# A change to a kernel

A Trainium2 kernel in raw Bass. Each change is traced through the code before it is run; then its result is given, and at the end why.

## The inputs

From the reference program:

~~~python
kernel_name = 'mk_adaln_ffn_d1_seqx_r8_032b1b'
_drawn_inputs = setup_inputs
def setup_inputs(seed: int=0):
    np.random.seed(seed)
    _w = jnp.asarray
    def _rec_inputs():
        import jax
        import jax.numpy as jnp
        _rk = jax.random.key(seed)
        x = -8.015e-05 + 0.9999 * jax.random.normal(jax.random.fold_in(_rk, 1), (64, 32, 256), jnp.float32)
        _lenS = 32 - jax.random.randint(jax.random.fold_in(_rk, 7), (64,), 0, max(1, 32 // 4) + 1, jnp.int32)
        _lenS2 = 32 - jax.random.randint(jax.random.fold_in(_rk, 8), (64,), 0, max(1, 32 // 4) + 1, jnp.int32)
        cond_1024 = 0.00191187 + 0.999416 * jax.random.normal(jax.random.fold_in(_rk, 11), (64, 128), jnp.float32)
        return (x, cond_1024)
    x, cond_1024 = _rec_inputs()
    def _L0_cond_setup():
        import jax, jax.numpy as jnp
        import numpy as np
        B, N, V_DIM, Q_DIM = (32, 100, 256, 128)
        key = jax.random.key(seed)
        k1, k2, k3, k4 = jax.random.split(key, 4)
        v = jax.random.normal(k1, (B, N, V_DIM), dtype=jnp.float32)
        q = jax.random.normal(k2, (B, Q_DIM), dtype=jnp.float32)
        W3 = jax.random.normal(k3, (Q_DIM, V_DIM), dtype=jnp.float32) * (1.0 / np.sqrt(Q_DIM))
        b3 = jnp.zeros((V_DIM,), dtype=jnp.float32)
        W2 = jax.random.normal(k4, (V_DIM, V_DIM), dtype=jnp.float32) * (1.0 / np.sqrt(V_DIM))
        b2 = jnp.zeros((V_DIM,), dtype=jnp.float32)
        return {'v': v, 'q': q, 'W3': W3, 'b3': b3, 'W2': W2, 'b2': b2}
    _L0_cond_all = _L0_cond_setup()
    _L0_cond_in = {k: v for k, v in _L0_cond_all.items() if k in ('W3', 'b3', 'W2', 'b2')}
    del _L0_cond_all
    def _L0_ffn_setup():
        import jax, jax.numpy as jnp
        import numpy as np
        from jax import lax
        H = 256
        I = 176
        E = 16
        TOP_K = 6
        IS = 2 * I
        def _swiglu(x, w13_, w2_):
            gu = x @ w13_.T
            g, u = jnp.split(gu, 2, axis=-1)
            return jax.nn.silu(g) * u @ w2_.T
        key = jax.random.key(seed)
        ks = jax.random.split(key, 6)
        return {'hidden_states': jax.random.normal(ks[0], (1, 256, H), jnp.float32), 'gate_w': jax.random.normal(ks[1], (E, H), jnp.float32) * 0.02, 'w13': jax.random.normal(ks[2], (E, 2 * I, H), jnp.float32) * 0.02, 'w2': jax.random.normal(ks[3], (E, H, I), jnp.float32) * 0.02, 'sw13': jax.random.normal(ks[4], (2 * IS, H), jnp.float32) * 0.02, 'sw2': jax.random.normal(ks[5], (H, IS), jnp.float32) * 0.02}
    _L0_ffn_all = _L0_ffn_setup()
    _L0_ffn_in = {k: v for k, v in _L0_ffn_all.items() if k in ('gate_w', 'w13', 'w2', 'sw13', 'sw2')}
    del _L0_ffn_all
    return {'x': x, 'cond_1024': cond_1024, 'L0_cond_W3': _L0_cond_in['W3'], 'L0_cond_b3': _L0_cond_in['b3'], 'L0_cond_W2': _L0_cond_in['W2'], 'L0_cond_b2': _L0_cond_in['b2'], 'L0_ffn_gate_w': _L0_ffn_in['gate_w'], 'L0_ffn_w13': _L0_ffn_in['w13'], 'L0_ffn_w2': _L0_ffn_in['w2'], 'L0_ffn_sw13': _L0_ffn_in['sw13'], 'L0_ffn_sw2': _L0_ffn_in['sw2']}
def setup_inputs(seed=0):
    import zlib
    import numpy as np
    out = dict(_drawn_inputs(seed))
    spreads = {'L0_cond_b3': (0.0, 0.1), 'L0_cond_b2': (0.0, 0.8)}
    factors = {}
    for name, (base, spread) in spreads.items():
        noise = np.random.default_rng([zlib.crc32(name.encode()), seed]).standard_normal(out[name].shape)
        drawn = base * np.exp(spread * noise) if base else spread * noise
        out[name] = jnp.asarray(drawn.astype(out[name].dtype))
    for name, factor in factors.items():
        out[name] = (out[name] * factor).astype(out[name].dtype)
    return out
~~~

## The kernel

This version passes the check below. Parts that the changes do not touch are left out, as marked.

~~~python
from contextlib import ExitStack
import concourse.bass as bass
from concourse import mybir
from concourse.alu_op_type import AluOpType as ALU
P = 128
F32 = mybir.dt.float32
F32R = mybir.dt.float32r
BF16 = mybir.dt.bfloat16
F16 = mybir.dt.float16
I32 = mybir.dt.int32
U32 = mybir.dt.uint32
ACT = mybir.ActivationFunctionType
AX = mybir.AxisListType
RING = 4
LAG = 6
AHEAD = 3
def reuse(eng, sem, value):
    if not (isinstance(value, int) and value <= 0):
        eng.wait_ge(sem, value)
def adaln_moe_ffn(nc, x_rows, xT, qT, w3, b3, w2c, b2, gateT, w13T, w2T, sw13T, sw2T,
                  ident, tri, ones, iota_e, iota_h, iota_p, token1, out, top_k):
    T, H = x_rows.shape
    KC = H // P
    B = qT.shape[1]
    N = T // B
    E = gateT.shape[2]
    I2 = w13T.shape[3]
    I = I2 // 2
    IC = I // KC
    SJ = sw2T.shape[1]
    GT = 512
    NG = T // GT
    BG = GT // N
    TG = GT // P
    TT = T // P
    TK = TT * top_k
# ... lines 37 to 47 stand in the diff
            return ctx.enter_context(nc.sbuf_tensor(name, shape, dt))
        def sem(name):
            return ctx.enter_context(nc.semaphore(name))
        w13_hi = sb("w13_hi", [P, E, KC, I2], F32R)
        w13_lo = sb("w13_lo", [P, E, KC, I2], F32R)
        w2_hi = sb("w2_hi", [IC, E, KC, H], F32R)
# ... lines 54 to 60 stand in the diff
        sil, hid_e = sil_h[:, 0:2], sil_h[:, 2:4]
        a_hi = sb("a_hi", [IC, 2, KC * P], F32R)
        a_lo = sb("a_lo", [IC, 2, KC * P], F32R)
        y_sb = sb("y_sb", [P, RING, H])
        gidx = sb("gather_index", [P, RING], U32)
        sidx = sb("scatter_index", [P, RING], U32)
# ... lines 67 to 74 stand in the diff
            at[0] = a + n
            return arena[:, a:a + n]
        x_g = [carve(KC * GT).rearrange("p (k n) -> p k n", k=KC) for _ in range(2)]
        w2c_sb = carve(KC * H).rearrange("p (k n) -> p k n", k=KC)
        assert at[0] <= R_END
        act_f = carve(2 * GT, 0).rearrange("p (b n) -> p b n", b=2)
        sel = carve(SEL)
        OH = HALF * P // 2
        OH2 = HALF * NT
        lo1 = [sel[:, b * (OH + OH2):][:, 0:OH].bitcast(F16).rearrange("p (m n) -> p m n", m=HALF) for b in range(2)]
        hi1 = [sel[:, b * (OH + OH2) + OH:][:, 0:OH2].bitcast(F16).rearrange("p (m v n) -> p m v n", m=HALF, v=2)
               for b in range(2)]
        early = [carve(KC * GT) for _ in range(EARLY)]
# ... lines 88 to 100 stand in the diff
        shifted = r_words(0, TE).rearrange("p (t e) -> p t e", e=E)
        expd = r_words(TE, TE).rearrange("p (t e) -> p t e", e=E)
        score = r_words(2 * TE, TE).rearrange("p (t e) -> p t e", e=E)
        slot_te = r_words(0, TE).rearrange("p (t e) -> p t e", e=E)
        top = r_words(3 * TE, TT * 8).rearrange("p (t k) -> p t k", k=8)
        topi = r_words(3 * TE + TT * 8, TT * 8).bitcast(U32).rearrange("p (t k) -> p t k", k=8)
        w_tok = sb("w_tok", [P, TT, top_k])
# ... lines 108 to 114 stand in the diff
        esm = sb("esm", [P, 6, E])
        esi = sb("esi", [P, 2, E], I32)
        te_p = sb("te_p", [P, 1])
        te = sb("te", [1, NT + 2 * RING], I32)
        idx_f = r_words(TE, 2 * NT).rearrange("p (v n) -> p v n", v=2)
        idx_t = r_words(2 * TE, 2 * NT).rearrange("p (v n) -> p v n", v=2)
# ... lines 121 to 126 stand in the diff
        iota_e_sb = sb("iota_e_sb", [P, E])
        iota_h_sb = sb("iota_h_sb", [P, P], F16)
        iota_p_sb = sb("iota_p_sb", [P, 1])
        token1_sb = sb("token1_sb", [P, TT])
        q_sb = sb("q_sb", [P, B])
        w3_sb = sil_h[:, 0:2].rearrange("p a n -> p (a n)")[:, 0:H]
        vsum = sil_h[:, 2:4].rearrange("p a n -> p (a n)")[:, 0:2 * KC * BG].rearrange("p (b k n) -> p b k n", b=2, k=KC)
        qemb = sb("qemb", [P, KC, B])
        b3_sb = sb("b3_sb", [P, KC])
# ... lines 136 to 142 stand in the diff
        ps_h, ps_y = [h_y[:, 0], h_y[:, 1]], [h_y[:, 2], h_y[:, 3]]
        ps_rank, ps_logit, ps_idx = ps_h[0], ps_h[1], ps_h[1]
        s_q = sem("q_loaded")
        s_c1 = sem("w2c_gate_loaded")
        s_c2 = sem("constants_loaded")
        s_sw = sem("shared_weights_loaded")
        s_xin = [sem(f"x_group_loaded{g}") for g in range(NG)]
        s_raw = [sem(f"raw_weights_loaded{i}") for i in range(RAWN)]
# ... lines 151 to 155 left out
        s_cond = sem("cond_in_psum")
        s_hid = sem("hid_ready")
        s_gate = sem("logits_in_psum")
        s_tr = sem("hid_transposed")
        s_row = sem("hid_rows_ready")
        s_rowst = sem("hid_rows_stored")
        s_late = sem("late_hid_stored")
        s_v = sem("vector_step")
# ... lines 164 to 172 left out
        s_idx = sem("indices_ready")
        s_zero = sem("zeros_set")
        s_sgu = sem("shared_gate_up_in_psum")
# ... lines 176 to 182 stand in the diff
        s_xgin = [sem(f"x_gathered{i}") for i in range(RING)]
        s_t1 = sem("x_transposed")
        s_xhi = sem("x_hi_ready")
# ... lines 186 to 188 left out
        s_h = sem("h_ready")
        s_t2 = sem("h_transposed")
        s_ahi = sem("a_hi_ready")
        s_alo = sem("a_lo_ready")
        s_yps = sem("y_in_psum")
        s_yout = sem("y_ready")
# ... lines 195 to 204 stand in the diff
            for q in rounds[:1]:
                args = (begin(q),) if begin else ()
                for r in range(RING):
                    body(q * RING + r, r, q, *args)
            with eng.Fori(1, NT // RING) as q:
# ... lines 210 to 212 left out
            for q in rounds[NT // RING:]:
# ... lines 214 to 218 left out
        PIECES = [(e, part, k) for e in range(E) for part in range(2) for k in range(KC)]
        def raw_piece(n):
            e, part, k = PIECES[n]
            r = n % RAWN
            return raw[:, r, 0:I2] if part == 0 else raw[0:IC, r, 0:H]
        def split_piece(w13, w2, n):
            e, part, k = PIECES[n]
            return w13[:, e, k] if part == 0 else w2[:, e, k]
        @block.sync
        def _(sp):
            sp.dma_start(q_sb[:, :], qT).then_inc(s_q, 16)
            sp.dma_start(w3_sb, w3).then_inc(s_q, 16)
            sp.dma_start(b3_sb[:, :], b3).then_inc(s_q, 16)
            sp.dma_start(x_g[0], xT[:, :, 0:GT]).then_inc(s_xin[0], 16)
            sp.dma_start(w2c_sb, w2c).then_inc(s_c1, 16)
            sp.dma_start(b2_sb[:, :], b2).then_inc(s_c1, 16)
            sp.dma_start(x_g[1], xT[:, :, GT:2 * GT]).then_inc(s_xin[1], 16)
            sp.dma_start(gate_sb[:, :, :], gateT).then_inc(s_c1, 16)
            for dst, src in ((ident_sb, ident), (tri_sb, tri), (ones_sb, ones), (iota_e_sb, iota_e),
                             (iota_h_sb, iota_h), (iota_p_sb, iota_p), (token1_sb, token1)):
                sp.dma_start(dst[:, :], src).then_inc(s_c2, 16)
            def load_raw(n):
                if n >= RAWN:
                    sp.wait_ge(s_wlo, n - RAWN + 1)
                e, part, k = PIECES[n]
                sp.dma_start(raw_piece(n), (w13T if part == 0 else w2T)[e, k]).then_inc(s_raw[n % RAWN], 16)
            n = 0
            while n < RAWN:
                load_raw(n)
                n += 1
            sp.dma_start(sw13[:, :, :, :], sw13T).then_inc(s_sw, 16)
            sp.dma_start(sw2[:, :, :], sw2T).then_inc(s_sw, 16)
            for g in range(NG):
                if g + 2 < NG:
                    sp.wait_ge(s_cond, g + 1)
                    sp.dma_start(x_g[g % 2], xT[:, :, (g + 2) * GT:(g + 3) * GT]).then_inc(s_xin[g + 2], 16)
                for _ in range(3 if g else 4):
                    load_raw(n)
                    n += 1
                if g >= EARLY:
# ... lines 259 to 304 stand in the diff
                pool.wait_ge(s_whi, n + 1)
# ... lines 306 to 312 stand in the diff
                    pool.sem_inc(s_carry, 1)
                    nc.gpsimd.indirect_dma_start(
                        out=xg[:, r, :], out_offset=None, in_=hid_dram,
                        in_offset=bass.IndirectOffsetOnAxis(ap=gidx[:, r:r + 1], axis=0),
                        bounds_check=T - 1, oob_is_err=True).then_inc(s_xgin[r], 16)
# ... lines 318 to 331 stand in the diff
                step(s, s % RING, s // RING)
            for r in range(RING):
                pool.wait_ge(s_scat[r], 16 * (NT // RING))
        def shared_act(n):
            return (act_f if n < EARLY * SJ else act_l)[:, n % 2]
        SHIFTED = 3 * NG + 2
        @block.scalar
        def _(act):
            split = [0]
            def split_hi(count):
                for _ in range(count):
                    n = split[0]
                    if n < len(PIECES):
                        act.wait_ge(s_raw[n % RAWN], 16 * (n // RAWN + 1))
                        nc.scalar.activation(split_piece(w13_hi, w2_hi, n), raw_piece(n), ACT.Copy).then_inc(s_whi, 1)
                        split[0] += 1
# ... lines 348 to 351 left out
            def to_rows(g):
                if g:
                    act.wait_ge(s_rowst, 16 * g)
                for i in range(TG):
                    act.wait_ge(s_tr, g * TG + i + 1)
                    nc.scalar.activation(rows4[:, i], ps_x[i % 2][:, 0:H], ACT.Copy).then_inc(s_row, 1)
            split_hi(2)
            act.wait_ge(s_c1, 16 * 3)
            for g in range(NG):
                act.wait_ge(s_cond, g + 1)
                bank = ps_gu if g % 2 == 0 else ps_y
                for m in range(KC):
                    nc.scalar.activation(hid[g][:, m], bank[m], ACT.Relu, bias=b2_sb[:, m:m + 1]).then_inc(s_hid, 1)
                split_hi(3)
                if g:
                    to_rows(g - 1)
            to_rows(NG - 1)
            def shared_silu(n):
                act.wait_ge(s_sgu, n + 1)
                reuse(act, s_sdown, n - 1)
                nc.scalar.activation(shared_act(n), gu_x[:, 2 * (n % 2)], ACT.Silu).then_inc(s_ssil, 1)
            act.wait_ge(s_v, SHIFTED)
            nc.scalar.activation(expd, shifted, ACT.Exp).then_inc(s_exp, 1)
            split_hi(4)
            for n in range(EARLY * SJ):
                shared_silu(n)
                split_hi(6)
            split_hi(len(PIECES))
            def step(s, r, q):
# ... lines 381 to 383 left out
                if live(s - 1):
                    act.wait_ge(s_gu, s + 1)
                    nc.scalar.activation(sil[:, (r - 1) % 2], ps_gu[(r - 1) % 2][:, 0:I], ACT.Silu).then_inc(s_sil, 1)
# ... lines 387 to 389 left out
            act.sem_inc(s_sil, 1)
            act.sem_inc(s_ahi, 2)
            steps(act, step, NT + 3)
            for n in range(EARLY * SJ, NG * SJ):
                shared_silu(n)
        @block.vector
        def _(dve):
            count = [0]
            def chain(ins):
                count[0] += 1
                ins.then_inc(s_v, 1)
                dve.wait_ge(s_v, count[0])
            nc.vector.memset(zeros_h[:, :], 0.0)
            nc.vector.memset(te[:, :], 0).then_inc(s_zero, 1)
            nc.vector.memset(mask[:, TT, :], 0.0).then_inc(s_zero, 1)
            for g in range(NG):
                dve.wait_ge(s_xin[g], 16)
                x4 = x_g[g % 2].rearrange("p k (b n) -> p k b n", n=N)
                chain(nc.vector.tensor_reduce(vsum[:, g % 2], x4, AX.X, ALU.add))
                for k in range(KC):
                    last = nc.vector.scalar_tensor_tensor(
                        x4[:, k], x4[:, k], float(N), vsum[:, g % 2, k, :].unsqueeze(2).to_broadcast([P, BG, N]),
                        ALU.mult, ALU.add)
                chain(last)
                if g == 0:
                    dve.wait_ge(s_qemb, 1)
                for k in range(KC):
                    last = nc.vector.tensor_tensor(
                        x4[:, k], x4[:, k],
                        qemb[:, k, g * BG:(g + 1) * BG].unsqueeze(2).to_broadcast([P, BG, N]), ALU.mult)
                last.then_inc(s_z, 1)
                count[0] += 1
                nc.vector.sem_inc(s_v, 1)
# ... lines 423 to 426 left out
            dve.wait_ge(s_gate, NG)
            dve.wait_ge(s_rowst, 16 * NG)
            dve.wait_ge(s_c2, 16 * 7)
# ... lines 430 to 441 left out
            chain(last)
            chain(nc.vector.tensor_copy(eidx[:, :].rearrange("p (t k) -> p t k", k=top_k), topi[:, :, 0:top_k]))
            sel_v = sel.rearrange("p (j e) -> p j e", e=E)
            chain(nc.vector.tensor_tensor(sel_v, eidx[:, :].unsqueeze(2).to_broadcast([P, TK, E]),
                                          iota_e_sb[:, :].unsqueeze(1).to_broadcast([P, TK, E]), ALU.is_equal))
            sel4 = sel.rearrange("p (t k e) -> p t k e", k=top_k, e=E)
            with nc.allow_low_precision("a mask of zeros and ones"):
                nc.vector.tensor_reduce(mask[:, 0:TT, :], sel.rearrange("p (t k e) -> p t e k", k=top_k, e=E),
                                        AX.X, ALU.add).then_inc(s_mask, 1)
            chain(nc.vector.tensor_reduce(esum, top[:, :, 0:top_k], AX.X, ALU.add))
            chain(nc.vector.tensor_scalar_add(rmax, esum, 1e-20))
# ... lines 453 to 468 stand in the diff
            chain(nc.vector.tensor_scalar(esi[:, 0, :], ps_rank[:, TE:TE + E], float(P - 1), None, ALU.add))
            chain(nc.vector.tensor_scalar(esi[:, 1, :], esi[:, 0, :], 7, None, ALU.arith_shift_right))
            nc.vector.memset(zero, 0.0)
            chain(nc.vector.tensor_copy(tiles, esi[:, 1, :]))
            chain(nc.vector.tensor_tensor_scan(ends, tiles, zero, 0.0, ALU.add, ALU.add))
            chain(nc.vector.tensor_tensor(begin, ends, tiles, ALU.subtract))
            chain(nc.vector.tensor_scalar(begin, begin, float(P), None, ALU.mult))
            chain(nc.vector.tensor_tensor(slot_te, ps_rank[:, 0:TE].rearrange("p (t e) -> p t e", e=E),
                                          begin.unsqueeze(1).to_broadcast([P, TT, E]), ALU.add))
            chain(nc.vector.tensor_scalar(le, ends, iota_p_sb[:, 0:1], None, ALU.is_le))
            chain(nc.vector.tensor_reduce(te_p[:, :], le, AX.X, ALU.add))
            nc.vector.tensor_scalar_min(te_p[:, :], te_p[:, :], float(E - 1)).then_inc(s_tep, 1)
            for k in range(top_k):
# ... lines 482 to 487 stand in the diff
            chain(nc.vector.tensor_scalar(slot_i[:, 1, :], slot_i[:, 0, :], 7, None, ALU.arith_shift_right))
            chain(nc.vector.tensor_copy(slot_hi[:, :], slot_i[:, 1, :]))
            chain(nc.vector.memset(hi1[0][:, 0, 1, :], 0.0))
            dve.wait_ge(s_teps, 1)
            nc.vector.tensor_copy(te[:, 3:3 + NT], ps_rank[0:1, 0:NT]).then_inc(s_te, 1)
            shared_mul(1)
            def one_hots(t):
                for half in range(2):
                    reuse(dve, s_idxmm, 2 * t + half - 1)
                    for m in range(HALF):
                        k = half * HALF + m
                        j = t * top_k + k
                        col = slice(j, j + 1) if isinstance(t, int) else bass.ds(j, 1)
# ... lines 501 to 503 left out
                        if k:
                            last = nc.vector.tensor_scalar(hi1[half][:, m, 1, :], iota_h_sb[:, 0:NT], slot_hi[:, col],
                                                           float(k), ALU.is_equal, ALU.mult)
                        last = nc.vector.tensor_scalar(lo1[half][:, m, :], iota_h_sb[:, :], slot_lo[:, col],
                                                       None, ALU.is_equal)
                    last.then_inc(s_oh, 1)
            one_hots(0)
            with dve.Fori(1, TG) as t:
                one_hots(t)
            shared_mul(2)
            for g in range(1, NG):
                with dve.Fori(g * TG, (g + 1) * TG) as t:
                    one_hots(t)
# ... lines 517 to 532 stand in the diff
            dve.wait_ge(s_late, 16 * (NG - EARLY))
            for s in range(AHEAD):
                gather_index(s, s)
# ... lines 536 to 545 stand in the diff
                    gather_index(s + AHEAD, (r + AHEAD) % RING)
# ... lines 547 to 553 stand in the diff
                                            ALU.subtract).then_inc(s_alo, 1)
                if live(s - 3):
                    rt = (r - 3) % RING
                    reuse(dve, s_scat[rt], 16 * (q + (r - 3) // RING))
                    t = s - 3
                    col = slice(t, t + 1) if isinstance(t, int) else bass.ds(t, 1)
                    nc.vector.tensor_copy(sidx[:, rt:rt + 1], s_all[:, col])
                    dve.wait_ge(s_yps, s + 1)
                    nc.vector.tensor_copy(y_sb[:, rt], ps_y[rt % 2][:, 0:H]).then_inc(s_yout, 1)
            dve.sem_inc(s_xlo, 1)
            dve.sem_inc(s_h, 2)
            dve.sem_inc(s_alo, 3)
            dve.sem_inc(s_yout, LAG)
            for s in range(2 * RING):
                step(s, s % RING, s // RING)
            with dve.Fori(2, NT // RING - 1) as q:
                for r in range(RING):
# ... lines 571 to 607 stand in the diff
            for k in range(KC):
                last = nc.tensor.matmul(ps_h[0][:, k * B:(k + 1) * B], w3_sb[:, k * P:(k + 1) * P], q_sb[:, :],
                                        start=True, stop=True)
            last.then_inc(s_qps, 1)
            pe.wait_ge(s_c1, 16 * 3)
            pe.wait_ge(s_c2, 16 * 7)
            def transpose(dst, src):
                return nc.tensor.matmul(dst, src, ident_sb[:, :], is_transpose=True, start=True, stop=True)
            def logits_and_rows(g):
                pe.wait_ge(s_hid, (g + 1) * KC)
                for i in range(TG):
                    c = (g * TG + i) * E
                    for k in range(KC):
                        last = nc.tensor.matmul(ps_logit[:, c:c + E], hid[g][:, k, i * P:(i + 1) * P], gate_sb[:, k],
                                                start=(k == 0), stop=(k == KC - 1))
                last.then_inc(s_gate, 1)
                for i in range(TG):
                    reuse(pe, s_row, g * TG + i - 1)
                    for k in range(KC):
                        last = transpose(ps_x[i % 2][:, k * P:(k + 1) * P], hid[g][:, k, i * P:(i + 1) * P])
                    last.then_inc(s_tr, 1)
            for g in range(NG):
                pe.wait_ge(s_z, g + 1)
                reuse(pe, s_hid, (g - 1) * KC)
                bank = ps_gu if g % 2 == 0 else ps_y
                for m in range(KC):
                    for k in range(KC):
                        last = nc.tensor.matmul(bank[m], w2c_sb[:, k, m * P:(m + 1) * P], x_g[g % 2][:, k],
                                                start=(k == 0), stop=(k == KC - 1))
                last.then_inc(s_cond, 1)
                if g:
                    logits_and_rows(g - 1)
            logits_and_rows(NG - 1)
            def shared_gu(n):
                g, j = n // SJ, n % SJ
                h = hid[g] if g < EARLY else hid_l[g - EARLY]
                if n == 0:
                    pe.wait_ge(s_sw, 32)
                    pe.wait_ge(s_row, NG * TG)
                reuse(pe, s_smul, n - 1)
# ... lines 648 to 651 left out
                last.then_inc(s_sgu, 1)
            def shared_down(n):
                g, j = n // SJ, n % SJ
                pe.wait_ge(s_smul, n + 1)
                if g and g < EARLY:
                    pe.wait_ge(s_base, 2 * g)
                for i in range(TG):
                    bank = h_y[:, (2 if g < EARLY else 2 * (g - EARLY)) + i // 2]
                    last = nc.tensor.matmul(bank[:, (i % 2) * H:(i % 2 + 1) * H],
                                            shared_act(n)[:, i * P:(i + 1) * P], sw2[:, j],
                                            start=(j == 0 and i % 2 == 0), stop=(j == SJ - 1), skip_group_check=True)
                last.then_inc(s_sdown, 1)
            def place(t):
                for half in range(2):
                    pe.wait_ge(s_oh, 2 * t + (half + 1))
                    for m in range(HALF):
                        last = nc.tensor.matmul(ps_idx[:, 0:2 * NT], lo1[half][:, m], hi1[half][:, m],
# ... lines 669 to 675 stand in the diff
            pe.wait_ge(s_zero, 2)
            nc.tensor.matmul(ps_rank[:, 0:TE + E], tri_sb[:, :], mask[:, :, :], start=True, stop=False)
            for t in range(TT):
                n = TT - t
                last = nc.tensor.matmul(ps_rank[:, (t + 1) * E:TE + E], ones_sb[:, :],
                                        mask[:, t, :].unsqueeze(1).to_broadcast([P, n, E]),
                                        start=False, stop=(t == TT - 1))
# ... lines 683 to 686 left out
            nc.tensor.matmul(ps_rank[0:1, 0:P], te_p[:, :], ident_sb[:, :], start=True, stop=True).then_inc(s_teps, 1)
# ... lines 688 to 705 left out
            pe.wait_ge(s_wlo, len(PIECES))
            pe.wait_ge(s_base, 2 * EARLY)
            pe.wait_ge(s_smul, EARLY * SJ)
# ... lines 709 to 713 left out
            def step(s, r, q, tile_expert):
# ... lines 715 to 730 left out
                if live(s - 2):
                    b = r % 2
                    pe.wait_ge(s_h, s + 1)
# ... lines 734 to 747 left out
            pe.sem_inc(s_gu, 1)
            pe.sem_inc(s_t2, 2)
            pe.sem_inc(s_yps, 3)
            steps(pe, step, NT + 3, experts)
            pe.wait_ge(s_hl, 16 * (NG - EARLY))
            pe.wait_ge(s_yout, LAG + NT)
# ... lines 754 to 759 left out
def kernel(**inputs):
# ... lines 761 to 766 left out
    B, N, H = x.shape
    T, KC = B * N, H // P
    w13, w2, sw13, sw2 = (a["L0_ffn_" + n] for n in ("w13", "w2", "sw13", "sw2"))
    E, I2 = w13.shape[:2]
    I = I2 // 2
    IS = sw13.shape[0] // 2
    SJ = -(-IS // P)
    TT = T // P
# ... lines 775 to 781 left out
    ins = {
# ... lines 783 to 797 left out
        "iota_e": np.tile(ar(E, dtype=np.float32), (P, 1)),
        "iota_h": np.tile(ar(P).astype(np.float16), (P, 1)),
# ... lines 800 to 802 left out
    ins = {k: np.ascontiguousarray(v) for k, v in ins.items()}
# ... lines 804 to 806 left out
    adaln_moe_ffn(nc, top_k=6, **aps)
    r = run_bass_kernel_spmd(nc, [ins], core_ids=[0])
    return r.results[0][_OUT].reshape(B, N, H)
~~~

## The check

Each version is built for the chip and then run in the instruction-level simulator with its race detector on. The run must end, and the outputs must be finite and agree with the reference within bounds. A version can fail by a data race, a semaphore race, a deadlock, NaN or inf, wrong values, a read of memory that it has not written, or a refusal by the build. The simulator fills memory that was never written with NaN and refuses most reads of bytes that still belong to an earlier tile.

## Change 1, to the kernel above

~~~diff
--- before.py
+++ after.py
@@ -37,11 +37,10 @@
     NT = -(-(TK + E - 1) // RING) * RING
     EARLY = NG // 2
     HALF = top_k // 2
-    SKIP = 1 << 15
-    assert NT <= P and top_k * T < SKIP
-    hid_dram = nc.dram_tensor("hid_rows", (T, H), F32, kind="Internal").ap()
-    y_dram = nc.dram_tensor("expert_rows", (T * top_k, H), F32, kind="Internal").ap()
-    base_dram = nc.dram_tensor("base_rows", (EARLY * GT, H), F32, kind="Internal").ap()
+    W = H + top_k
+    assert NT <= P
+    hid_dram = nc.dram_tensor("hid_rows", (T, W), F32, kind="Internal").ap()
+    sums = [nc.dram_tensor(f"sum{i}", (T + P, H), F32, kind="Internal").ap() for i in range(2)]
     late_dram = nc.dram_tensor("late_hid", (NG - EARLY, P, KC, GT), F32, kind="Internal").ap()
     with ExitStack() as ctx:
         def sb(name, shape, dt=F32):
@@ -54,7 +53,7 @@
         w2_lo = sb("w2_lo", [IC, E, KC, H], F32R)
         sw13 = sb("sw13", [P, KC, 2, SJ * P])
         sw2 = sb("sw2", [P, SJ, H])
-        xg = sb("x_gathered", [P, RING, H])
+        xg = sb("x_gathered", [P, RING, W])
         x_hi = sb("x_hi", [P, 2, KC * P], F32R)
         x_lo = sb("x_lo", [P, 2, KC * P], F32R)
         sil_h = sb("silu_and_h", [P, 4, I])
@@ -67,8 +66,7 @@
         RAWN = 4
         SEL = TK * E
         R_END = GT * KC + SEL
-        LATE = (NG - EARLY) * KC * GT
-        arena = sb("arena", [P, R_END + EARLY * KC * GT + TG * H + RAWN * I2])
+        arena = sb("arena", [P, max(R_END + EARLY * KC * GT + TG * H + RAWN * I2, (NG + 3) * TG * H)])
         at = [0]
         def carve(n, start=None):
             a = at[0] if start is None else start
@@ -88,13 +86,17 @@
         rows = carve(TG * H)
         raw = carve(RAWN * I2).rearrange("p (r n) -> p r n", r=RAWN)
         hid = [h.rearrange("p (k n) -> p k n", k=KC) for h in early]
-        hid += [b[:, :, :].rearrange("p r n -> p (r n)").rearrange("p (k n) -> p k n", k=KC) for b in (xg, y_sb)]
+        hid += [b[:, :, :].rearrange("p r n -> p (r n)")[:, 0:KC * GT].rearrange("p (k n) -> p k n", k=KC)
+                for b in (xg, y_sb)]
         base = [h.rearrange("p (t n) -> p t n", t=TG) for h in early]
         rows4 = rows.rearrange("p (t n) -> p t n", t=TG)
-        YT = 3
-        y_t = [carve(top_k * H, n * top_k * H).rearrange("p (k n) -> p k n", k=top_k) for n in range(YT)]
-        hid_l = [carve(KC * GT).rearrange("p (k n) -> p k n", k=KC) for _ in range(NG - EARLY)]
-        act_l = xg[:, :, :].rearrange("p r n -> p (r n)").rearrange("p (b n) -> p b n", b=2)
+        def sums_of_group(a):
+            return a.rearrange("p (t n) -> p t n", t=TG)
+        hid_l = [carve(KC * GT, g * KC * GT).rearrange("p (k n) -> p k n", k=KC) for g in range(NG - EARLY)]
+        sum_a = [sums_of_group(carve(TG * H)) for _ in range(NG - 1)]
+        sum_a.append(y_sb[:, :, :])
+        sum_b = [sums_of_group(carve(TG * H)) for _ in range(2)]
+        act_l = xg[:, :, :].rearrange("p r n -> p (r n)")[:, 0:2 * GT].rearrange("p (b n) -> p b n", b=2)
         def r_words(a, n):
             return rows[:, a:a + n]
         TE = TT * E
@@ -108,7 +110,7 @@
         rsmall = sb("rsmall", [P, 3, TT])
         eidx = sb("eidx", [P, TK])
         slot = sb("slot", [P, TK])
-        slot_i = sb("slot_i", [P, 2, TK], I32)
+        slot_i = r_words(TE, 2 * TK).bitcast(I32).rearrange("p (v n) -> p v n", v=2)
         slot_lo = sb("slot_lo", [P, TK])
         slot_hi = sb("slot_hi", [P, TK])
         mask = sb("mask", [P, TT + 1, E], BF16)
@@ -121,6 +123,10 @@
         assert 2 * NT <= TE
         g_all = sb("g_all", [P, NT], U32)
         s_all = sb("s_all", [P, NT], U32)
+        k_all = sb("k_all", [P, NT])
+        w_pick = sb("w_pick", [P, 2, top_k])
+        w_slot = sb("w_slot", [P, 2])
+        past_end = sb("past_end", [P, 1])
         ident_sb = sb("ident_sb", [P, P])
         tri_sb = sb("tri_sb", [P, P], BF16)
         ones_sb = sb("ones_sb", [P, P], BF16)
@@ -136,7 +142,8 @@
         b2_sb = sb("b2_sb", [P, KC])
         gate_sb = sb("gate_sb", [P, KC, E])
         zeros_h = sb("zeros_h", [P, P], F16)
-        odd = sil_h[:, :, :].rearrange("p a n -> p (a n)")[:, 0:2 * H].rearrange("p (b n) -> p b n", b=2)
+        assert 2 * (OH + OH2) + H <= SEL
+        zero_row = sel[:, SEL - H:]
         gu_x = ctx.enter_context(nc.psum_tensor("gu_x", [P, 4, GT], F32))
         h_y = ctx.enter_context(nc.psum_tensor("h_y", [P, 4, GT], F32))
         ps_gu, ps_x = [gu_x[:, 0], gu_x[:, 1]], [gu_x[:, 2], gu_x[:, 3]]
@@ -176,7 +183,9 @@
         s_ssil = sem("shared_silu_ready")
         s_smul = sem("shared_act_ready")
         s_sdown = sem("shared_down_done")
-        s_xt = sem("x_rows_loaded")
+        s_sum0 = sem("sums_initialised")
+        s_wst = sem("weights_stored")
+        s_w = sem("weights_ready")
         s_base = sem("base_ready")
         s_basest = sem("base_stored")
         s_gi = sem("gather_index_ready")
@@ -195,10 +204,10 @@
         s_scat = [sem(f"y_scattered{i}") for i in range(RING)]
         s_carry = sem("carries_a_wait")
         s_hl = sem("late_hid_loaded")
-        s_yt = [sem(f"expert_rows_loaded{i}") for i in range(YT)]
-        s_acc = [sem(f"sum_loaded{i}") for i in range(RING)]
-        s_done = sem("token_tile_done")
-        s_out = [sem(f"out_stored{i}") for i in range(RING)]
+        s_suma = [sem(f"sum_loaded{g}") for g in range(NG)]
+        s_add = sem("sums_added")
+        s_done = sem("late_half_done")
+        s_out = sem("out_stored")
         block = ctx.enter_context(nc.Block())
         def steps(eng, body, last, begin=None):
             rounds = range(-(-last // RING))
@@ -259,46 +268,48 @@
                     sp.wait_ge(s_hid, (g + 1) * KC)
                     sp.dma_start(late_dram[g - EARLY], hid[g]).then_inc(s_late, 16)
                 sp.wait_ge(s_row, (g + 1) * TG)
-                sp.dma_start(hid_dram[g * GT:(g + 1) * GT, :].rearrange("(t p) n -> p t n", p=P),
+                sp.dma_start(hid_dram[g * GT:(g + 1) * GT, 0:H].rearrange("(t p) n -> p t n", p=P),
                              rows4).then_inc(s_rowst, 16)
-            for g in range(EARLY):
-                while n < len(PIECES) * (g + 1) // EARLY:
-                    load_raw(n)
-                    n += 1
-                sp.wait_ge(s_sgu, (g + 1) * SJ)
-                sp.dma_start(base[g], x_rows[g * GT:(g + 1) * GT, :].rearrange("(t p) n -> p t n", p=P))\
-                  .then_inc(s_xt, 16)
+            def rows_of(dram, g):
+                return dram[g * GT:(g + 1) * GT, :].rearrange("(t p) n -> p t n", p=P)
+            sp.dma_start(sums[0][T:T + P, :], x_rows[0:P, :]).then_inc(s_sum0, 16)
+            sp.dma_start(sums[1][T:T + P, :], x_rows[0:P, :]).then_inc(s_sum0, 16)
+            for g in range(NG):
+                sp.dma_start(sums[0][g * GT:(g + 1) * GT, :], x_rows[g * GT:(g + 1) * GT, :]).then_inc(s_sum0, 16)
+            sp.wait_ge(s_w, 1)
+            sp.dma_start(hid_dram[:, H:W].rearrange("(t p) k -> p t k", p=P), w_tok[:, :, :]).then_inc(s_wst, 16)
+            sp.wait_ge(s_zero, 3)
+            for g in range(EARLY, NG):
+                sp.dma_start(rows_of(sums[1], g), zero_row.unsqueeze(1).to_broadcast([P, TG, H])).then_inc(s_sum0, 16)
+            while n < len(PIECES):
+                load_raw(n)
+                n += 1
             for g in range(EARLY):
                 sp.wait_ge(s_base, (g + 1) * 2)
-                sp.dma_start(base_dram[g * GT:(g + 1) * GT, :].rearrange("(t p) n -> p t n", p=P), base[g])\
-                  .then_inc(s_basest, 16)
+                sp.dma_start(rows_of(sums[1], g), base[g]).then_inc(s_basest, 16)
             sp.wait_ge(s_basest, 16 * EARLY)
             sp.wait_ge(s_late, 16 * (NG - EARLY))
+            sp.wait_ge(s_sum0, 16 * (2 + NG + NG - EARLY))
             sp.wait_ge(s_yout, LAG + 1)
             for g in range(NG - EARLY):
                 sp.dma_start(hid_l[g], late_dram[g]).then_inc(s_hl, 16)
             for r in range(RING):
                 sp.wait_ge(s_scat[r], 16 * (NT // RING))
-            def load_y(t):
-                sp.dma_start(y_t[t % YT], y_dram[t * P * top_k:(t + 1) * P * top_k, :]
-                             .rearrange("(p k) n -> p k n", k=top_k)).then_inc(s_yt[t % YT], 16)
-            def load_acc(t):
-                src = base_dram if t < EARLY * TG else x_rows
-                sp.dma_start(y_sb[:, t % RING], src[t * P:(t + 1) * P, :]).then_inc(s_acc[t % RING], 16)
-            for t in range(YT):
-                load_y(t)
-                load_acc(t)
-            for t in range(TT):
-                if t + YT < TT:
-                    if t >= 1:
-                        sp.wait_ge(s_out[(t - 1) % RING], 16 * ((t - 1) // RING + 1))
-                    load_acc(t + YT)
-                sp.wait_ge(s_done, t + 1)
-                if t + YT < TT:
-                    load_y(t + YT)
-                sp.dma_start(out[t * P:(t + 1) * P, :], y_sb[:, t % RING]).then_inc(s_out[t % RING], 16)
-            for r in range(RING):
-                sp.wait_ge(s_out[r], 16 * (TT // RING))
+            def store_out(g):
+                sp.wait_ge(s_add, g + 1)
+                sp.dma_start(rows_of(out, g), sum_a[g]).then_inc(s_out, 16)
+            for g in range(NG):
+                if g >= 2:
+                    store_out(g - 2)
+                sp.dma_start(sum_a[g], rows_of(sums[0], g)).then_inc(s_suma[g], 16)
+                sp.dma_start(sum_b[g % 2], rows_of(sums[1], g)).then_inc(s_suma[g], 16)
+            for g in range(EARLY, NG):
+                for b in range(2):
+                    sp.wait_ge(s_done, 2 * (g - EARLY) + b + 1)
+                    at_t = g * GT + b * GT // 2
+                    sp.dma_start(out[at_t:at_t + GT // 2, :].rearrange("(t p) n -> p t n", p=P),
+                                 sum_a[g][:, 2 * b:2 * b + 2, :]).then_inc(s_out, 16)
+            sp.wait_ge(s_out, 16 * (EARLY + 2 * (NG - EARLY)))
         @block.gpsimd
         def _(pool):
             for n in range(len(PIECES)):
@@ -306,7 +317,10 @@
                 nc.gpsimd.tensor_sub(split_piece(w13_lo, w2_lo, n), raw_piece(n),
                                      split_piece(w13_hi, w2_hi, n).bitcast(F32)).then_inc(s_wlo, 1)
             pool.wait_ge(s_rowst, 16 * NG)
+            pool.wait_ge(s_wst, 16)
             pool.wait_ge(s_late, 16 * (NG - EARLY))
+            pool.wait_ge(s_sum0, 16 * (2 + NG + NG - EARLY))
+            pool.wait_ge(s_basest, 16 * EARLY)
             def step(s, r, q):
                 if live(s):
                     pool.wait_ge(s_gi, s + 1)
@@ -318,14 +332,15 @@
                 t, rt = s - LAG, (r - LAG) % RING
                 if live(t):
                     pool.wait_ge(s_yout, s + 1)
+                    reuse(pool, s_scat[(rt - 2) % RING], 16 * (q + (r - LAG - 2) // RING + 1))
                     pool.sem_inc(s_carry, 1)
                     nc.gpsimd.indirect_dma_start(
-                        out=y_dram, out_offset=bass.IndirectOffsetOnAxis(ap=sidx[:, rt:rt + 1], axis=0),
-                        in_=y_sb[:, rt, :], in_offset=None,
-                        bounds_check=T * top_k - 1, oob_is_err=False).then_inc(s_scat[rt], 16)
-            for s in range(2 * RING):
+                        out=sums[r % 2], out_offset=bass.IndirectOffsetOnAxis(ap=sidx[:, rt:rt + 1], axis=0),
+                        in_=y_sb[:, rt, :], in_offset=None, compute_op=ALU.add,
+                        bounds_check=T + P - 1, oob_is_err=True).then_inc(s_scat[rt], 16)
+            for s in range(3 * RING):
                 step(s, s % RING, s // RING)
-            with pool.Fori(2, NT // RING) as q:
+            with pool.Fori(3, NT // RING) as q:
                 for r in range(RING):
                     step(q * RING + r, r, q)
             for s in range(NT, NT + LAG):
@@ -453,16 +468,17 @@
             chain(nc.vector.reciprocal(rec, rmax))
             chain(nc.vector.tensor_tensor(w_tok[:, :, :], top[:, :, 0:top_k],
                                           rec.unsqueeze(2).to_broadcast([P, TT, top_k]), ALU.mult))
+            nc.vector.sem_inc(s_w, 1)
             def shared_mul(n):
                 dve.wait_ge(s_ssil, n + 1)
                 a = shared_act(n)
                 nc.vector.tensor_tensor(a, a, gu_x[:, 2 * (n % 2) + 1], ALU.mult).then_inc(s_smul, 1)
-            def base_add(g):
-                dve.wait_ge(s_xt, 16 * (g + 1))
+            def base_copy(g):
+                dve.wait_ge(s_sgu, (g + 1) * SJ)
                 dve.wait_ge(s_sdown, (g + 1) * SJ)
                 for b in range(2):
                     v = base[g][:, 2 * b:2 * b + 2, :].rearrange("p t n -> p (t n)")
-                    nc.vector.tensor_tensor(v, v, ps_y[b], ALU.add).then_inc(s_base, 1)
+                    nc.vector.tensor_copy(v, ps_y[b]).then_inc(s_base, 1)
             shared_mul(0)
             tiles, ends, begin, zero, le = (esm[:, n, :] for n in range(5))
             dve.wait_ge(s_rank, 1)
@@ -482,6 +498,7 @@
                 last = nc.vector.tensor_tensor(sel4[:, :, k], sel4[:, :, k], slot_te, ALU.mult)
             chain(last)
             chain(nc.vector.tensor_reduce(slot[:, :], sel_v, AX.X, ALU.add))
+            nc.vector.memset(zero_row, 0.0).then_inc(s_zero, 1)
             chain(nc.vector.tensor_copy(slot_i[:, 0, :], slot[:, :]))
             chain(nc.vector.tensor_scalar(slot_i[:, 1, :], slot_i[:, 0, :], P - 1, None, ALU.bitwise_and))
             chain(nc.vector.tensor_copy(slot_lo[:, :], slot_i[:, 1, :]))
@@ -517,16 +534,16 @@
                 if g + 2 < EARLY * SJ:
                     shared_mul(g + 2)
                 if g == 1:
-                    base_add(0)
+                    base_copy(0)
             dve.wait_ge(s_idxps, 1)
             chain(nc.vector.tensor_copy(idx_f[:, :, :], ps_idx[:, 0:2 * NT].rearrange("p (v n) -> p v n", v=2)))
+            nc.vector.tensor_copy(k_all[:, :], idx_f[:, 1, :])
             nc.vector.tensor_scalar(g_all[:, :], idx_f[:, 0, :], -1.0, 0.0, ALU.add, ALU.max)
-            chain(nc.vector.tensor_scalar(idx_t[:, 0, :], idx_f[:, 0, :], 0.0, float(SKIP), ALU.is_equal, ALU.mult))
-            chain(nc.vector.scalar_tensor_tensor(idx_t[:, 1, :], idx_f[:, 0, :], float(top_k), idx_f[:, 1, :],
-                                                 ALU.mult, ALU.add))
-            chain(nc.vector.scalar_tensor_tensor(idx_f[:, 1, :], idx_t[:, 1, :], float(-top_k), idx_t[:, 0, :],
+            chain(nc.vector.tensor_scalar(past_end[:, :], iota_p_sb[:, 0:1], float(T + 1), None, ALU.add))
+            chain(nc.vector.tensor_scalar(idx_t[:, 0, :], idx_f[:, 0, :], 0.0, past_end[:, 0:1],
+                                          ALU.is_equal, ALU.mult))
+            chain(nc.vector.scalar_tensor_tensor(s_all[:, :], idx_f[:, 0, :], -1.0, idx_t[:, 0, :],
                                                  ALU.add, ALU.add))
-            chain(nc.vector.tensor_copy(s_all[:, :], idx_f[:, 1, :]))
             def gather_index(s, r):
                 col = slice(s, s + 1) if isinstance(s, int) else bass.ds(s, 1)
                 nc.vector.tensor_copy(gidx[:, r:r + 1], g_all[:, col]).then_inc(s_gi, 1)
@@ -536,10 +553,13 @@
             for n in range(NG + 2, EARLY * SJ):
                 shared_mul(n)
             for g in range(1, EARLY):
-                base_add(g)
+                base_copy(g)
             def step(s, r, q):
                 if live(s):
                     dve.wait_ge(s_xhi, s + 1)
+                    col = slice(s, s + 1) if isinstance(s, int) else bass.ds(s, 1)
+                    nc.vector.scalar_tensor_tensor(w_pick[:, r % 2], iota_e_sb[:, 0:top_k], k_all[:, col], xg[:, r, H:W],
+                                                   ALU.is_equal, ALU.mult, accum_out=w_slot[:, r % 2:r % 2 + 1])
                     nc.vector.tensor_tensor(x_lo[:, r % 2], ps_x[r % 2][:, 0:KC * P], x_hi[:, r % 2].bitcast(F32),
                                             ALU.subtract).then_inc(s_xlo, 1)
                 if not isinstance(s, int) or s + AHEAD < NT:
@@ -547,7 +567,8 @@
                 if live(s - 1):
                     b = (r - 1) % 2
                     dve.wait_ge(s_sil, s + 1)
-                    nc.vector.tensor_tensor(hid_e[:, b], sil[:, b], ps_gu[b][:, I:I2], ALU.mult).then_inc(s_h, 1)
+                    nc.vector.scalar_tensor_tensor(hid_e[:, b], sil[:, b], w_slot[:, b:b + 1], ps_gu[b][:, I:I2],
+                                                   ALU.mult, ALU.mult).then_inc(s_h, 1)
                 if live(s - 2):
                     dve.wait_ge(s_ahi, s + 1)
                     nc.vector.tensor_tensor(a_lo[:, r % 2], ps_h[r % 2][0:IC, 0:KC * P], a_hi[:, r % 2].bitcast(F32),
@@ -571,37 +592,21 @@
                     step(q * RING + r, r, q)
             for s in range(NT - RING, NT + 3):
                 step(s, s % RING, s // RING)
-            n = EARLY * SJ
-            seq = [0]
-            for t in range(TT):
-                if n < NG * SJ:
+            def add_sums(g):
+                dve.wait_ge(s_suma[g], 32)
+                nc.vector.tensor_tensor(sum_a[g], sum_a[g], sum_b[g % 2], ALU.add).then_inc(s_add, 1)
+            for i in range(NG - EARLY):
+                for j in range(SJ):
+                    n = (EARLY + i) * SJ + j
                     shared_mul(n)
-                    n += 1
-                acc, part = y_sb[:, t % RING], odd[:, t % 2]
-                y = y_t[t % YT]
-                dve.wait_ge(s_yt[t % YT], 16 * (t // YT + 1))
-                dve.wait_ge(s_acc[t % RING], 16 * (t // RING + 1))
-                late = t >= EARLY * TG
-                if late:
-                    dve.wait_ge(s_sdown, (t // TG + 1) * SJ)
-                    i = t - EARLY * TG
-                for k in range(top_k):
-                    if k >= 2:
-                        dve.wait_ge(s_v, count[0] - 1)
-                    if k == 1:
-                        if late:
-                            ins = nc.vector.scalar_tensor_tensor(
-                                part, y[:, k], w_tok[:, t, k:k + 1],
-                                h_y[:, i // 2, (i % 2) * H:(i % 2 + 1) * H], ALU.mult, ALU.add)
-                        else:
-                            ins = nc.vector.tensor_scalar(part, y[:, k], w_tok[:, t, k:k + 1], None, ALU.mult)
-                    else:
-                        dst = part if k % 2 else acc
-                        ins = nc.vector.scalar_tensor_tensor(dst, y[:, k], w_tok[:, t, k:k + 1], dst, ALU.mult, ALU.add)
-                    ins.then_inc(s_v, 1)
-                    count[0] += 1
-                dve.wait_ge(s_v, count[0])
-                nc.vector.tensor_tensor(acc, acc, part, ALU.add).then_inc(s_done, 1)
+                    if n - EARLY * SJ < NG:
+                        add_sums(n - EARLY * SJ)
+                dve.wait_ge(s_sdown, (EARLY + i + 1) * SJ)
+                for b in range(2):
+                    v = sum_a[EARLY + i][:, 2 * b:2 * b + 2, :].rearrange("p t n -> p (t n)")
+                    if b == 0:
+                        dve.wait_ge(s_add, EARLY + i + 1)
+                    nc.vector.tensor_tensor(v, v, h_y[:, 2 * i + b], ALU.add).then_inc(s_done, 1)
         @block.tensor
         def _(pe):
             pe.wait_ge(s_q, 16 * 3)
@@ -669,7 +674,7 @@
                                                 start=False, stop=False, skip_group_check=True)
                     last.then_inc(s_idxmm, 1)
             def zero_pass(start):
-                return nc.tensor.matmul(ps_idx[:, 0:2 * NT], zeros_h[:, :], iota_h_sb[:, 0:1].to_broadcast([P, 2 * NT]),
+                return nc.tensor.matmul(ps_idx[:, 0:2 * NT], zeros_h[:, 0:P], iota_h_sb[:, 0:1].to_broadcast([P, 2 * NT]),
                                         start=start, stop=not start, skip_group_check=True)
             shared_gu(0)
             pe.wait_ge(s_mask, 1)
~~~

### Trace

1. Hunks in order, with T=2048, H=256, KC=2, GT=512, NG=4, TG=4, EARLY=2, SJ=3, TT=16, TK=96, E=16, NT=112, RAWN=4, 64 pieces.
 - Sizes: `W`=262. `hid_dram` is widened and `sums[0..1]` replace `y_dram` and `base_dram`.
 - `xg` gets row width W. The arena becomes a max.
 - `hid`, `hid_l`, `sum_a`, `sum_b` and `act_l` are carved again.
 - `slot_i` moves into `rows`. New: `k_all`, `w_pick`, `w_slot`, `past_end`, and `zero_row` in `sel`.
 - Semaphores: `s_sum0`, `s_wst`, `s_w`, `s_suma`, `s_add` and `s_out` are new, `s_xt` and the old load semaphores are gone, and `s_zero` gains a third increment.
 - SP: stores of initial sums and weights, two new waits before the remaining raw loads, and a new tail.
 - Pool: more start waits, an accumulating scatter ordered two tiles back, and three peeled rounds.
 - DVE: `sem_inc(s_w)`, `base_copy`, the `zero_row` memset, new index arithmetic, the weight pick, the weight folded into h, and a new tail.
 - PE: `zeros_h[:, 0:P]`, the same extent.

2. Arena. The old total is 2560 + 2048 + 1024 + 1408 = 7040 words; the new one is max(7040, 7·1024) = 7168. `hid_l` takes 0..2047, `sum_a[0..2]` 2048..5119 and `sum_b` 5120..7167, which fits exactly. `zero_row` is `sel[1280:1536]`; the one-hots end at 2·(192+336)=1056, so they do not touch. Net growth per partition is 96+512+448+48+8+4−768 = 348 bytes, which is small.

3. SP's early part. `while n < RAWN: load_raw(n)` loads pieces 0..3. The group loop `for _ in range(3 if g else 4)` brings n to 8, 11, 14, 17. Pieces 0..16 are therefore issued when that loop ends. The removed block then loaded up to 32 at once (`while n < len(PIECES) * (g + 1) // EARLY`), with no wait other than those inside `load_raw`. The new text stores sums first, then has `sp.wait_ge(s_w, 1)`, the weight store, `sp.wait_ge(s_zero, 3)`, the zero stores, and only then `while n < len(PIECES): load_raw(n)`. Does any engine need piece 17 in order to release those two waits?

4. First wait, `s_w`. DVE increments it after the `w_tok` chain, which needs the Exp from ACT. ACT's order is `split_hi(2)`, then `split_hi(3)` four times (14 pieces, 0..13), `to_rows(NG - 1)`, `act.wait_ge(s_v, SHIFTED)`, and Exp. Pieces 0..13 are all among the 17 issued. `load_raw(16)` waits for `s_wlo` 13, which is met after 13 splits. `s_w` therefore arrives and SP passes it.

5. Second wait, `s_zero` at 3. The printed increments are the memset of `te` (1), the memset of `mask` (2) and the new `nc.vector.memset(zero_row, 0.0).then_inc(s_zero, 1)` (3). The last stands after `chain(nc.vector.tensor_reduce(slot[:, :], sel_v, ...))`, well below `shared_mul(0)`. `shared_mul(0)` begins with `dve.wait_ge(s_ssil, n + 1)`, that is `s_ssil` >= 1. DVE cannot issue the memset before ACT's first `shared_silu`.

6. ACT after the Exp: `split_hi(4)` comes before `for n in range(EARLY * SJ): shared_silu(n)`. It handles n = 14, 15, 16, 17. For n=17 it runs `act.wait_ge(s_raw[17 % 4], 16 * (17 // 4 + 1))`, which is `s_raw[1]` >= 80. Pieces with remainder 1 issued so far are 1, 5, 9, 13, so the semaphore stands at 64. Piece 17 comes only from SP's loop after `s_zero` 3.

7. Could unseen lines break this ring? Lines 348–351 of ACT are omitted. `split[0]` only grows, so another `split_hi` there could only make ACT need more pieces sooner. `s_raw` is incremented by `load_raw` on SP alone in what is printed. The preceding `s_zero` protocol has two increments, matching PE's `wait_ge(s_zero, 2)`, and the constant 3 names the new one. The ring is:
 - SP waits for `s_zero`=3 from DVE.
 - DVE waits for `s_ssil`=1 from ACT.
 - ACT waits for `s_raw[1]`=80 from SP.
 No engine timing alters it: each of the three is an in-order wait ahead of the other's supply.

8. Could something fail before the ring closes? The sum stores from `x_rows` write fresh DRAM, with rows 2048..2175 inside T+P. The weight store writes columns 256..261 and the row stores write columns 0..255, so they are disjoint. `w_tok` is complete through `chain` before `sem_inc(s_w)`. No race appears here.

9. Operands for the build. The accumulating scatter is issued from GpSimd, which the Trainium skill's DMA page requires for accumulation. `w_slot` and `past_end` are [P,1] fp32 pointer scalars. The h product has one PSUM tensor input, `ps_gu`, within the PSUM page's limit of one. No printed operand is plainly illegal.

10. Scatter logic, which would run later. Real slots have `idx_f`=token+1, giving `s_all`=token. Empty slots give −1+(p+2049)=2048+p, unique and in bounds. The wait `q + (r - LAG - 2) // RING + 1` for t=s−6 equals (t−2)//4+1, so scatters into the same sum tensor are ordered; t=2 waits for 16 on `s_scat[0]`. `s_sum0` totals 2+4+2=8 DMAs, 128, equal to `16 * (2 + NG + NG - EARLY)`.

11. `w_slot` is written at step s, before `x_lo` increments `s_xlo`. Its read at s+1 waits for `s_sil`, which follows `s_gu`, with the gate and up matmuls consuming x_lo in between, so the value is settled. The next write of that parity follows one step later on the same engine. Nothing fails here.

12. `slot_i` at `rows` words 256..447 lies over `expd`, which is consumed before `w_tok` is formed. `idx_f` takes the words only after the slots are split. This also closes, though execution does not get that far.

13. Weighing: the one fault found is the three-engine ring of steps 3–7, met on every schedule about when routing begins. The arithmetic behind it is 17 pieces issued against 18 required. The forecast is that the run stops with SP on `s_zero`, DVE on `s_ssil` and ACT on `s_raw[1]`.

Verdict before the run: it deadlocks (chance of passing: 3 in 100).

### Result

The version deadlocked.

~~~text
DeadlockException: Deadlock detected!
simulate(): machine quiescent with 75 timeline(s) still parked — deadlock:
  core 0 I-124: parked on SemWait { wait: SyncWait { sync_type: semaphore, id: 135, ant_name: Some("zeros_set"), wait_mode: sem_ge_imm, wait_value: Some(3), wait_reg: None }, receive_overhead_ns: 0 }
  core 0 I-1837: parked on SemWait { wait: SyncWait { sync_type: semaphore, id: 138, ant_name: Some("shared_act_ready"), wait_mode: sem_ge_imm, wait_value: Some(1), wait_reg: None }, receive_overhead_ns: 29 }
  core 0 I-292: parked on SemWait { wait: SyncWait { sync_type: semaphore, id: 112, ant_name: Some("weights_hi"), wait_mode: sem
~~~

## Trying a fix

Steps 5 and 6 found this. SP's I-124 is parked on `zeros_set` >= 3; `shared_act_ready` >= 1 is PE awaiting DVE's first product, and the cut `weights_hi` line is likely Pool awaiting piece 17. The raw loads must precede SP's `s_zero` wait, which the change placed first.

~~~diff
--- before.py
+++ after.py
@@ -279,10 +279,10 @@
             sp.wait_ge(s_w, 1)
             sp.dma_start(hid_dram[:, H:W].rearrange("(t p) k -> p t k", p=P), w_tok[:, :, :]).then_inc(s_wst, 16)
+            while n < len(PIECES):
+                load_raw(n)
+                n += 1
             sp.wait_ge(s_zero, 3)
             for g in range(EARLY, NG):
                 sp.dma_start(rows_of(sums[1], g), zero_row.unsqueeze(1).to_broadcast([P, TG, H])).then_inc(s_sum0, 16)
-            while n < len(PIECES):
-                load_raw(n)
-                n += 1
             for g in range(EARLY):
                 sp.wait_ge(s_base, (g + 1) * 2)
~~~

Past `s_w`, the loads of pieces 17 to 63 now have only the waits inside `load_raw`, for splits by Pool that follow ACT's, and no printed wait there needs the zero stores. DVE can reach its memset, then SP stores zeros before Pool scatters. `zero_row` stays clear of the one-hots until those stores finish, and the counts are unchanged. The main risk is a hidden fault in the accumulating scatter, the weight pick or the new tail, none of which has yet run. Chance of passing: 80 in 100.

The patched version failed with a data race.

~~~text
RaceCondition: Single-core race (core 0)
WRITE(w_slot) without proper synchronization with prior op READ(w_slot) which is DVE instruction #391, but this WRITE is only synchronized with DVE instructions through #386.
Prior Instruction I-1415 : DVE TensorScalarPtr wait:S[silu_ready]>=2 out=[dt.float32@silu_and_h_set+352:[[704, 128], [1, 176]]] in=[dt.float32@silu_and_h_set:[[704, 128], [1, 176]], dt.float32@w_slot_set:[[2, 128], [1, 1]], dt.float32@gu_x_set+176:[[2048, 128], [1, 176]]] op0=AluOpType.mult reverse0=False op1=AluOpType.mult reverse1=False apply_transpose=False is_tensor_scalar_addr=False is_scalar_tensor_tensor=True is_tensor_tensor_scan=False negate_second_output=False  update:S[h_ready]++1
[cut]
~~~

### A second try, on top of the first

The deadlock is gone and a fault it hid now shows. Prior I-1415, DVE #391, is the h product: it waits for `silu_ready` >= 2, so it runs in step 1 and reads `w_slot` column 0 for tile 0. The pick of step 2 writes column 0 through `accum_out`, but DVE is synchronized only through its #386. The rest is cut. Step 11 saw the same engine two steps apart and passed it; program order is not completion. The change's `w_slot` set this off. The pick of step s needs h(s-2) complete. `s_h` starts at 2, and h(t) raises it to t+3, so the count is s+1, already met for s = 0 and 1. A wait there also orders the reuse of `w_pick`. No other printed pointer scalar is rewritten while unwaited.

~~~diff
--- before.py
+++ after.py
@@ -559,4 +559,5 @@
                     dve.wait_ge(s_xhi, s + 1)
                     col = slice(s, s + 1) if isinstance(s, int) else bass.ds(s, 1)
+                    dve.wait_ge(s_h, s + 1)
                     nc.vector.scalar_tensor_tensor(w_pick[:, r % 2], iota_e_sb[:, 0:top_k], k_all[:, col], xg[:, r, H:W],
                                                    ALU.is_equal, ALU.mult, accum_out=w_slot[:, r % 2:r % 2 + 1])
~~~

The wait counts h(s-2), which DVE issued one step earlier, so it closes the reuse of `w_slot` and needs nothing later from another engine. h(s-1) raises `s_h` only after this wait, so the count is not disturbed. It takes no space. The accumulating scatters and the new tail have still to run; their printed counts agree, which leaves an unseen hazard there as the main risk. Chance of passing: 82 in 100.

The patched version passed the check.

The pass confirms that both patches together satisfy the check: the ring is open, and the pick of each step waits for the product that last read its `w_slot` column. It proves no hunk alone, and the patched version was not run on a chip. The patches cure both faults and keep the change. They give up the early zero stores, now behind all raw loads, and any overlap of a pick with h(s-2).

## Why change 1 failed

The rule comes from the code: an engine passes its waits in program order, so loads written after a wait cannot feed what must release it. In the earlier kernel the loop up to 32 pieces followed directly, with only the waits inside `load_raw`. A chip would hang as well, since the waits are in the program (not run).

The second rule comes from the check's race detector: program order on DVE does not show that an earlier read of a pointer scalar has completed, so a reused slot needs an explicit drain or a wait that covers the reader: one that counts it, or that counts something ordered after it. The printed part of the race message does not name the writer, but the pick is the only printed instruction that writes `w_slot`. No chip run shows whether this reuse would give wrong values there. Before the change the h product read no such slot.

The trace in hindsight. The forecast was right, and by the real cause. Steps 5 and 6 decided it, and their counts hold. The printed part of the message shows SP's wait of the ring; the waits of DVE and ACT follow from the code, and the first patch, which moved only the raw loads, ended the deadlock. One slip, in step 1: `s_out` "are new" is false, since the old code already had `s_out` as a list of RING semaphores and the change makes it one. Step 11's "Nothing fails here" is also false: its argument for the read holds, but the next write of the same parity was the race that the first repair uncovered. Steps 10 and 12 were not reached by the first run; the patched version ran through those lines and passed. Step 9 is settled as far as the build goes: the first message comes from `simulate()`, so the build had accepted the operands.

To carry over. When a new wait is put on an engine ahead of work that used to follow without it, such as these loads, count what is issued before the wait and compare it with what the other engines consume before they can reach the awaited increment. When a small result is kept in alternating slots, look also, before each rewrite, for an explicit drain or a wait that counts the last reader or something ordered after it, even on one engine.
